# A change to a kernel

A Trainium2 kernel in raw Bass. Each change is traced through the code before it is run; then its result is given, and at the end why.

## The inputs

From the reference program:

~~~python
kernel_name = 'mk_cond_resid_d4_seqx_r4_8ca259'
~~~

The reference program's inputs, by name, type and shape:

~~~text
x: float32 [64, 64, 512]
itok_B_0_3: int32 [64]
itok_B_0_6: int32 [64]
itok_B_0_7: int32 [64]
itok_B_1_198: int32 [64]
L0_cond_W_base: float32 [512, 512]
L0_cond_Wt: float32 [512, 512]
L0_cond_A: float32 [4, 16, 512]
L0_cond_B_w: float32 [4, 512, 16]
L0_cond_Wp: float32 [512, 512]
L0_cond_scaling: float32 [4]
L1_cond_W: float32 [512, 512]
L1_cond_A: float32 [8, 16, 512]
L1_cond_Bm: float32 [8, 512, 16]
L1_cond_scalings: float32 [8]
L2_cond_weights: float32 [8, 64, 64]
L3_cond_weights: float32 [200, 64, 64]
~~~

## The kernel

This version passes the check below. Parts that the changes do not touch are left out, as marked.

~~~python
from contextlib import ExitStack
import concourse.bass as bass
from concourse import mybir
ALU = mybir.AluOpType
ACT = mybir.ActivationFunctionType
F32 = mybir.dt.float32
F32R = mybir.dt.float32r
I32 = mybir.dt.int32
PART = 128
BATCH = 64
SEQ = 64
D = 512
RANK = 16
E0 = 4
E1 = 8
E2 = 8
E3 = 200
KC = D // PART
PAIRS = BATCH * SEQ // PART
QUAD = 4
QUADS = PAIRS // QUAD
R0 = E0 * RANK
R1 = E1 * RANK
T0_ROWS = E1 * R0
ZR = 4 * RANK
def p_slot(i):
    return QUAD * (i & 1)
def wait(eng, sem, value):
    if not isinstance(value, int) or value > 0:
        eng.wait_ge(sem, value)
# ... lines 31 to 38 stand in the diff
        ident = sb("ident", [PART, PART])
        ident2 = sb("ident2", [PART, SEQ])
        owner = sb("owner", [PART, E1])
        ids = sb("ids", [PART, 4, BATCH], I32)
        code_part = sb("code_part", [1, 3, BATCH], I32)
        ef_code = sb("ef_code", [1, PAIRS], I32)
        g_code = sb("g_code", [1, QUADS], I32)
# ... lines 46 to 55 stand in the diff
        b1_sb = sb("b1_sb", [PART, E1, KC, RANK])
# ... lines 57 to 93 stand in the diff
        p_ps = ctx.enter_context(nc.psum_tensor("p_ps", [PART, D], F32))
        bank = [y_ps[0][:, 0:D], y_ps[0][:, D:], y_ps[1][:, 0:D], y_ps[1][:, D:],
                o_ps[0][:, :], o_ps[1][:, :], z_ps[:, :], p_ps[:, :]]
# ... lines 97 to 109 stand in the diff
        setup_act = sem("setup_act")
        setup_dve = sem("setup_dve")
        table_out = sem("table_out")
        iota_set, code_step, code_set, rows_set = sem("iota_set"), sem("code_step"), sem("code_set"), sem("rows_set")
        w2_placed = sem("w2_placed")
        p_done, ph_set, pl_set = sem("p_done"), sem("ph_set"), sem("pl_set")
        x_in = [sem(f"x_in{h}") for h in range(2)]
        xh_set, xl_set = sem("xh_set"), sem("xl_set")
        y_done, yh_set, yl_set = sem("y_done"), sem("yh_set"), sem("yl_set")
        rest_set = sem("rest_set")
        u_placed = sem("u_placed")
        z_done, zh_set, zl_set = sem("z_done"), sem("zh_set"), sem("zl_set")
        v_in = [sem(f"v_in{u}") for u in range(QUAD)]
        o_done, o_set = sem("o_done"), sem("o_set")
        o_out = [sem(f"o_out{h}") for h in range(2)]
# ... lines 125 to 151 stand in the diff
                             x_rows[:, bass.ds(QUAD * i + 2 * h, 2), :]).then_inc(x_in[h], 16)
            def store(i, h):
                sp.wait_ge(o_set, QUAD * i + 2 * h + 2)
                sp.dma_start(out_rows[:, bass.ds(QUAD * i + 2 * h, 2), :],
                             o_sb[:, 2 * h:2 * h + 2, :]).then_inc(o_out[h], 16)
            for h in range(2):
                load(0, h)
            sp.wait_ge(code_set, 1)
            def fetch_v(i, u):
                wait(sp, o_done, QUAD * (i - 1) + u + 1)
                code = sp.value_load(ef_code[0:1, bass.ds(QUAD * i + u, 1)], min_val=0, max_val=(E0 * E1) ** 2 - 1)
                for b in range(2):
                    ef = (code >> (5 * b)) & (E0 * E1 - 1)
                    f = (code >> (5 * b + 2)) & (E1 - 1)
                    for part, row in ((0, ef * RANK), (1, f * RANK + T0_ROWS)):
                        to = 32 * b + 16 * part
                        sp.dma_start(v_sel[u][to:to + RANK, :, :].rearrange("p h d -> p (h d)").bitcast(F32),
                                     v_table[bass.ds(row, RANK), :]).then_inc(v_in[u], 16)
            sp.wait_ge(setup_dve, DVE_DONE["v1_low"])
            sp.dma_start(v_table[T0_ROWS:, :],
                         v1_parts[:, :, :].rearrange("p h d -> p (h d)").bitcast(F32)).then_inc(table_out, 16)
            for n in range(E1 // 2):
                sp.wait_ge(setup_dve, DVE_DONE[f"t0_{n}_low"])
# ... lines 175 to 181 stand in the diff
                for h in range(2):
                    if not last:
                        load(i + 1, h)
# ... lines 185 to 189 left out
            with sp.Fori(1, QUADS - 1) as i:
                turn(i)
            turn(QUADS - 1, last=True)
            for h in range(2):
                sp.wait_ge(o_out[h], 16 * QUADS)
        @block.gpsimd
        def _(pool):
            nc.gpsimd.iota(lane[:, :], pattern=[[0, PAIRS]], base=0, channel_multiplier=1).then_inc(iota_set, 1)
            nc.gpsimd.memset(ident[:, :], 0.0).then_inc(ones_set, 1)
            nc.gpsimd.memset(owner[:, :], 1.0).then_inc(ones_set, 1)
            pool.wait_ge(ones_set, 2)
            nc.gpsimd.affine_select(out=ident[:, :], in_=ident[:, :], compare_op=ALU.not_equal, fill=1.0,
                                    base=0, pattern=[[-1, PART]], channel_multiplier=1).then_inc(ident_set, 1)
            nc.gpsimd.affine_select(out=owner[:, :], in_=owner[:, :], compare_op=ALU.is_ge, fill=0.0,
                                    base=0, pattern=[[-RANK, E1]], channel_multiplier=1).then_inc(ones_set, 1)
            pool.wait_ge(ones_set, 3)
            nc.gpsimd.affine_select(out=owner[:, :], in_=owner[:, :], compare_op=ALU.is_ge, fill=0.0,
                                    base=RANK - 1, pattern=[[RANK, E1]], channel_multiplier=-1).then_inc(ident_set, 1)
            for t in w2_diag:
# ... lines 209 to 222 stand in the diff
                    for part, e in ((0, (code >> (5 * b)) & (E0 - 1)), (1, ((code >> (5 * b + 2)) & (E1 - 1)) + E0)):
                        col = 32 * b + 16 * part
                        nc.gpsimd.tensor_copy(
# ... lines 226 to 233 stand in the diff
                for u in range(QUAD):
                    if not (last and u >= 2):
                        pool.wait_ge(z_done, QUAD * i + u + 1)
                        place_u(i + (u + 2) // QUAD, (u + 2) % QUAD)
            turn(0)
            with pool.Fori(1, QUADS - 1) as i:
                turn(i)
# ... lines 241 to 252 stand in the diff
            def read(name, dst, src):
# ... lines 254 to 277 stand in the diff
                wait(act, y_done, QUAD * i + u - 1)
                nc.scalar.activation(xh[u % 2][:, :], x_raw[:, u, :], ACT.Copy).then_inc(xh_set, 1)
            def high_y(i, u):
# ... lines 281 to 283 left out
                nc.scalar.activation(yh[u % 2][:, :, :],
                                     y_ps[u % 2][:, :].rearrange("p (k h t) -> p h k t", k=KC, h=2)[:, 0],
                                     ACT.Copy).then_inc(yh_set, 1)
            def high_p(i):
                act.wait_ge(p_done, i + 1)
                wait(act, y_done, QUAD * (i - 1))
                for b in range(2):
                    rows = slice(SEQ * b, SEQ * b + SEQ)
                    nc.scalar.activation(p_mix[rows, bass.ds(p_slot(i), QUAD), 0, rows],
                                         p_ps[rows, 0:QUAD * SEQ].rearrange("p (n d) -> p n d", d=SEQ),
                                         ACT.Copy).then_inc(ph_set, 1)
            def copy_out(i, u):
                act.wait_ge(o_done, QUAD * i + u + 1)
                wait(act, o_out[u // 2], 16 * i)
                nc.scalar.activation(o_sb[:, u, :], o_ps[u % 2][:, :], ACT.Copy).then_inc(o_set, 1)
            def step(i, u, last):
# ... lines 300 to 304 left out
                for b in range(2):
                    rows, toks = slice(ZR // 2 * b, ZR // 2 * b + ZR // 2), slice(SEQ * b, SEQ * b + SEQ)
                    nc.scalar.activation(zh[u % 2][rows, toks], z_ps[rows, toks], ACT.Copy).then_inc(zh_set, 1)
                if not (last and u >= QUAD - 2):
                    split_x(i, u + 2)
# ... lines 310 to 319 stand in the diff
            with act.Fori(1, QUADS - 1) as i:
                for u in range(QUAD):
                    step(i, u, False)
# ... lines 323 to 325 left out
        def _(dve):
            def link(ins):
                steps[0] += 1
# ... lines 329 to 334 stand in the diff
                half = slice(SEQ * b, SEQ * b + SEQ)
                link(nc.vector.tensor_scalar(lane64[half, :], lane[half, :], float(-SEQ * b), None, ALU.add))
                last = nc.vector.scalar_tensor_tensor(
                    out=w3_rows[half, :], in0=ids[half, 3, :].rearrange("p (j b) -> p b j", b=2)[:, b],
                    scalar=float(SEQ), in1=lane64[half, :], op0=ALU.mult, op1=ALU.add)
# ... lines 340 to 342 left out
            link(nc.vector.scalar_tensor_tensor(out=code_part[:, 0, :], in0=ids[0:1, 1, :], scalar=float(E0),
                                                in1=ids[0:1, 0, :], op0=ALU.mult, op1=ALU.add))
            ef = code_part[:, 0, :].rearrange("p (j b) -> p b j", b=2)
            link(nc.vector.scalar_tensor_tensor(out=ef_code[:, :], in0=ef[:, 1], scalar=float(E0 * E1),
                                                in1=ef[:, 0], op0=ALU.mult, op1=ALU.add))
            src, n, step_of = ids[0:1, 2, :], BATCH // 2, float(E2)
            for to in (code_part[:, 1, 0:BATCH // 2], code_part[:, 2, 0:BATCH // 4], g_code[:, :]):
                two = src.rearrange("p (j b) -> p b j", b=2)
                last = nc.vector.scalar_tensor_tensor(out=to, in0=two[:, 1], scalar=step_of, in1=two[:, 0],
                                                      op0=ALU.mult, op1=ALU.add)
                src, step_of = to, step_of * step_of
                if to.shape[1] > QUADS:
# ... lines 355 to 418 stand in the diff
                wait(dve, y_done, QUAD * i + u - 1)
                nc.vector.tensor_tensor(xl[u % 2][:, :], x_raw[:, u, :], xh[u % 2][:, :].bitcast(F32),
                                        ALU.subtract).then_inc(xl_set, 1)
            def low_y(i, u):
# ... lines 423 to 426 left out
                rest = y_rest[u % 2][:, :].rearrange("p (k t) -> p k t", k=KC)
                nc.vector.tensor_tensor(rest, y[:, 0], yh[u % 2][:, :, :].bitcast(F32),
                                        ALU.subtract).then_inc(rest_set, 1)
                dve.wait_ge(rest_set, QUAD * i + u + 1)
                nc.vector.tensor_tensor(yl[u % 2][:, :, :], y[:, 1], rest, ALU.add).then_inc(yl_set, 1)
            def low_p(i):
                dve.wait_ge(ph_set, 2 * (i + 1))
                wait(dve, y_done, QUAD * (i - 1))
                for b in range(2):
                    rows = slice(SEQ * b, SEQ * b + SEQ)
                    now = p_mix[rows, bass.ds(p_slot(i), QUAD), :, rows].rearrange("p n h d -> p h n d")
                    nc.vector.tensor_tensor(now[:, 1],
                                            p_ps[rows, 0:QUAD * SEQ].rearrange("p (n d) -> p n d", d=SEQ),
# ... lines 440 to 446 stand in the diff
            def place_w2(i):
                wait(dve, p_done, i)
                code = dve.value_load(g_code[0:1, bass.ds(i, 1)], min_val=0, max_val=E2 ** (2 * QUAD) - 1)
                for u in range(QUAD):
                    for b in range(2):
                        g = (code >> (3 * (2 * u + b))) & (E2 - 1)
                        rows = slice(SEQ * b, SEQ * b + SEQ)
                        nc.vector.tensor_copy(w2_diag[u][rows, rows],
                                              w2T[rows, bass.ds(g, 1), :].rearrange("p a c -> p (a c)")
                                              ).then_inc(w2_placed, 1)
            def step(i, u, last):
# ... lines 458 to 464 left out
                for b in range(2):
                    rows, toks = slice(ZR // 2 * b, ZR // 2 * b + ZR // 2), slice(SEQ * b, SEQ * b + SEQ)
                    nc.vector.tensor_tensor(zl[u % 2][rows, toks], z_ps[rows, toks],
                                            zh[u % 2][rows, toks].bitcast(F32), ALU.subtract).then_inc(zl_set, 1)
                if not (last and u >= QUAD - 2):
                    split_x(i, u + 2)
                if u == 1 and not last:
# ... lines 472 to 482 stand in the diff
            with dve.Fori(1, QUADS - 1) as i:
                for u in range(QUAD):
                    step(i, u, False)
            for u in range(QUAD):
                step(QUADS - 1, u, True)
# ... lines 488 to 504 stand in the diff
                                               w1_sb[:, o, PART * k:PART * k + PART], ident[:, :])
                last.then_inc(setup_ps, 1)
            pe.wait_ge(wp_in, 16)
            for s in range(KC):
                for o in range(KC):
                    last = nc.tensor.transpose(bank_of(f"wpT_{s}")[:, PART * o:PART * o + PART],
                                               wp_sb[:, o, s::KC], ident[:, :])
                last.then_inc(setup_ps, 1)
            pe.wait_ge(a1_in, 16)
            free_bank("a1T")
            for k in range(KC):
# ... lines 516 to 584 stand in the diff
                wait(pe, pl_set, 2 * i)
                for u in range(QUAD):
                    last = mm(p_ps[:, SEQ * u:SEQ * u + SEQ], w2_diag[u][:, :],
                              w3_all[:, bass.ds(QUAD * i + u, 1), :].rearrange("p a d -> p (a d)"), True, True)
                last.then_inc(p_done, 1)
            def mix(i, u):
                i, u = i + u // QUAD, u % QUAD
                pe.wait_ge(xl_set, QUAD * i + u + 1)
                wait(pe, yl_set, QUAD * i + u - 1)
                if u == 0:
                    pe.wait_ge(pl_set, 2 * (i + 1))
                both = p_mix[:, bass.ds(p_slot(i) + u, 1), :, :].rearrange("p a h d -> p (a h d)")
                for k in range(KC):
                    at = 2 * PART * k
                    cols = slice(PART * k, PART * k + PART)
                    mm(y_ps[u % 2][:, at:at + 2 * PART], xh[u % 2][:, cols], both, True, False)
                    last = mm(y_ps[u % 2][:, at:at + PART], xl[u % 2][:, cols],
                              p_mix[:, bass.ds(p_slot(i) + u, 1), 0, :].rearrange("p a d -> p (a d)"), False, True)
                last.then_inc(y_done, 1)
            def step(i, u, last):
                if u == 1 and not last:
                    token_mix(i + 1)
                if not (last and u == QUAD - 1):
                    mix(i, u + 1)
# ... lines 609 to 612 left out
                z = z_ps[0:ZR, 0:PART]
                for k in range(KC):
                    mm(z, u_sel[n][:, 0, k, :], yh[n][:, k, :], k == 0, False)
                    mm(z, u_sel[n][:, 0, k, :], yl[n][:, k, :], False, False)
                    done = mm(z, u_sel[n][:, 1, k, :], yh[n][:, k, :], False, k == KC - 1)
# ... lines 618 to 634 stand in the diff
                for u in range(QUAD):
                    step(i, u, False)
# ... lines 637 to 656 left out
~~~

## The check

Each version is built for the chip and then run in the instruction-level simulator with its race detector on. The run must end, and the outputs must be finite and agree with the reference within bounds. A version can fail by a data race, a semaphore race, a deadlock, NaN or inf, wrong values, a read of memory that it has not written, or a refusal by the build. The simulator fills memory that was never written with NaN and refuses most reads of bytes that still belong to an earlier tile.

## Change 1, to the kernel above

~~~diff
--- before.py
+++ after.py
@@ -31,8 +31,8 @@
 def build(nc, x, e0_ids, e1_ids, e2_ids, e3_ids, w_base, w_t, a0, b0, w_p, s0, w1, a1, b1, s1, w2, w3, out):
     ctx = ExitStack()
     with ctx:
-        def sb(name, shape, dt=F32):
-            return ctx.enter_context(nc.sbuf_tensor(name, shape, dt))
+        def sb(name, shape, dt=F32, of=ctx):
+            return of.enter_context(nc.sbuf_tensor(name, shape, dt))
         def sem(name):
             return ctx.enter_context(nc.semaphore(name))
         v_table = nc.dram_tensor("v_table", [T0_ROWS + R1, 2 * D], F32, kind="Internal").ap()
@@ -46,10 +46,33 @@
         lane = sb("lane", [PART, PAIRS], I32)
         lane64 = sb("lane64", [PART, PAIRS], I32)
         w3_rows = sb("w3_rows", [PART, PAIRS], I32)
-        wb_sb = sb("wb_sb", [PART, KC, D])
-        wt_sb = sb("wt_sb", [PART, KC, D])
-        wp_sb = sb("wp_sb", [PART, KC, D])
-        w1_sb = sb("w1_sb", [PART, KC, D])
+        first = ExitStack()
+        w1_sb = sb("w1_sb", [PART, KC, D], of=first)
+        wp_sb = sb("wp_sb", [PART, KC, D], of=first)
+        first.close()
+        t0_parts = sb("t0_parts", [PART, E1 // 2, 2, D], F32R, of=first)
+        first.close()
+        o_sb = sb("o_sb", [PART, QUAD, D])
+        yh = [sb(f"yh{n}", [PART, KC, PART], F32R) for n in range(2)]
+        yl = [sb(f"yl{n}", [PART, KC, PART], F32R) for n in range(2)]
+        second = ExitStack()
+        wb_sb = sb("wb_sb", [PART, KC, D], of=second)
+        wt_sb = sb("wt_sb", [PART, KC, D], of=second)
+        second.close()
+        xh = [sb(f"xh{n}", [PART, D], F32R) for n in range(2)]
+        xl = [sb(f"xl{n}", [PART, D], F32R) for n in range(2)]
+        y_rest = [sb(f"y_rest{n}", [PART, D]) for n in range(2)]
+        u_sel = [sb(f"u_sel{n}", [PART, 2, KC, ZR], F32R) for n in range(2)]
+        third = ExitStack()
+        wpT = sb("wpT", [PART, 2, KC, D], F32R, of=third)
+        third.close()
+        g01 = sb("g01", [PART, 2, KC, D], F32R)
+        fourth = ExitStack()
+        wt = sb("wt", [PART, 2, KC, D], F32R, of=fourth)
+        fourth.close()
+        v_sel = [sb(f"v_sel{u}", [PART, 2, D], F32R) for u in range(QUAD)]
+        wb = sb("wb", [PART, 2, KC, D], F32R)
+        g1 = sb("g1", [PART, 2, KC, D], F32R)
         a0_sb = sb("a0_sb", [R0, D])
         a1_sb = sb("a1_sb", [PART, D])
         b0_sb = sb("b0_sb", [PART, E0, KC, RANK])
@@ -57,37 +80,29 @@
         s0_sb = sb("s0_sb", [PART, E0])
         s1_sb = sb("s1_sb", [PART, E1])
         w2_sb = sb("w2_sb", [PART, E2 // 2, SEQ])
-        b0_by = sb("b0_by", [PART, KC, E0, RANK])
+        b0_by = sb("b0_by", [PART, 2, KC, E0, RANK], F32R)
+        b0_now = sb("b0_now", [PART, KC, E0, RANK])
         b1_by = sb("b1_by", [PART, KC, E1, RANK])
-        g1 = sb("g1", [PART, KC, D])
-        wpT = sb("wpT", [PART, KC, D])
-        a0T = sb("a0T", [PART, KC, R0])
-        a1T = sb("a1T", [PART, KC, R1])
-        v0T = sb("v0T", [PART, KC, 2, R0])
+        a0T = sb("a0T", [PART, 2, KC, R0], F32R)
+        a1T = sb("a1T", [PART, 2, KC, R1], F32R)
+        v0 = sb("v0", [R0, D])
+        v0T = sb("v0T", [PART, 2, KC, 2, R0], F32R)
+        u0T = sb("u0T", [R0, D])
+        gu1T = sb("gu1T", [PART, D])
         v1 = sb("v1", [PART, D])
         v1_parts = sb("v1_parts", [PART, 2, D], F32R)
-        cross = sb("cross", [PART, E1, R0])
+        cross_all = sb("cross_all", [PART, E1, R0])
+        cross = sb("cross", [PART, 2, E1, R0], F32R)
         v0g1 = sb("v0g1", [PART, D])
         t0_sum = sb("t0_sum", [PART, 2, D])
-        t0_parts = sb("t0_parts", [PART, E1 // 2, 2, D], F32R)
-        gh = sb("gh", [PART, KC, D], F32R)
-        gl = sb("gl", [PART, KC, D], F32R)
         u_tab = sb("u_tab", [PART, 2, KC, E0 + E1, RANK], F32R)
         w2T = sb("w2T", [PART, E2, SEQ])
         w3_all = sb("w3_all", [PART, PAIRS, SEQ])
         p_mix = sb("p_mix", [PART, 2 * QUAD, 2, PART], F32R)
         w2_diag = [sb(f"w2_diag{u}", [PART, PART]) for u in range(QUAD)]
         x_raw = sb("x_raw", [PART, QUAD, D])
-        xh = [sb(f"xh{n}", [PART, D], F32R) for n in range(2)]
-        xl = [sb(f"xl{n}", [PART, D], F32R) for n in range(2)]
-        yh = [sb(f"yh{n}", [PART, KC, PART], F32R) for n in range(2)]
-        yl = [sb(f"yl{n}", [PART, KC, PART], F32R) for n in range(2)]
-        y_rest = [sb(f"y_rest{n}", [PART, D]) for n in range(2)]
-        u_sel = [sb(f"u_sel{n}", [PART, 2, KC, ZR], F32R) for n in range(2)]
         zh = [sb(f"zh{n}", [PART, PART], F32R) for n in range(2)]
         zl = [sb(f"zl{n}", [PART, PART], F32R) for n in range(2)]
-        v_sel = [sb(f"v_sel{u}", [PART, 2, D], F32R) for u in range(QUAD)]
-        o_sb = sb("o_sb", [PART, QUAD, D])
         y_ps = [ctx.enter_context(nc.psum_tensor(f"y_ps{n}", [PART, 2 * D], F32)) for n in range(2)]
         o_ps = [ctx.enter_context(nc.psum_tensor(f"o_ps{n}", [PART, D], F32)) for n in range(2)]
         z_ps = ctx.enter_context(nc.psum_tensor("z_ps", [PART, D], F32))
@@ -97,13 +112,13 @@
         ones_set = sem("ones_set")
         ident_set = sem("ident_set")
         ident2_set = sem("ident2_set")
-        zero_set = sem("zero_set")
+        zero_set, v_zero = sem("zero_set"), sem("v_zero")
         ids_in = sem("ids_in")
         a1_in, w1_in, wb_in = sem("a1_in"), sem("w1_in"), sem("wb_in")
         a0_in, wt_in, wp_in = sem("a0_in"), sem("wt_in"), sem("wp_in")
         b0_in, b1_in, w2_in = sem("b0_in"), sem("b1_in"), sem("w2_in")
-        w3_in = sem("w3_in")
-        wb_plus = sem("wb_plus")
+        w3_in = [sem(f"w3_in{n}") for n in range(2)]
+        w1_plus, wb_plus = sem("w1_plus"), sem("wb_plus")
         b_scaled = sem("b_scaled")
         w3_plus = sem("w3_plus")
         setup_ps = sem("setup_ps")
@@ -125,27 +140,30 @@
         x_rows = x.rearrange("(n b) s d -> n (b s) d", b=2).rearrange("n p d -> p n d")
         out_rows = out.rearrange("(n b) s d -> n (b s) d", b=2).rearrange("n p d -> p n d")
         w3_flat = w3.rearrange("e c d -> (e c) d")
-        ORDER = ["g1_0", "g1_1", "g1_2", "g1_3", "wpT_0", "wpT_1", "wpT_2", "wpT_3",
-                 "a1T", "v1", "v0T", "cross", "v0g1", "t0_0", "t0_1", "t0_2", "t0_3",
-                 "w2T", "a0T", "u0", "gu1", "g01_0", "g01_1", "g01_2", "g01_3"]
-        ACT_STEPS = ["g1_0", "g1_1", "g1_2", "g1_3", "wpT_0", "wpT_1", "wpT_2", "wpT_3",
-                     "a1T", "v1", "v1_high", "v0g1", "t0_0_high", "t0_1_high", "t0_2_high", "t0_3_high",
-                     "u0", "gu1", "g01_0", "g01_1", "g01_2", "g01_3"]
-        DVE_STEPS = ["g1_0", "g1_1", "g1_2", "g1_3", "v1_low", "v0T", "cross",
+        ORDER = {"g1_0": 0, "g1_1": 1, "g1_2": 2, "g1_3": 3, "wpT_0": 4, "wpT_1": 5, "wpT_2": 6, "wpT_3": 7,
+                 "a1T": 0, "a0T": 1, "w2T": 2, "v1": 3, "v0": 4, "gu1T": 5, "v0T": 6, "u0T": 7,
+                 "v0g1": 0, "cross": 1, "gu1": 2, "u0": 3, "t0_0": 4, "t0_1": 5, "t0_2": 6, "t0_3": 7,
+                 "g01_0": 4, "g01_1": 5, "g01_2": 6, "g01_3": 2}
+        ACT_STEPS = ["g1_0", "g1_1", "g1_2", "g1_3", "wb_high", "wpT_0", "wpT_1", "wpT_2", "wpT_3",
+                     "a1T", "a0T", "b0_high", "v1", "v1_high", "wt_high", "v0", "gu1T", "v0T", "u0T",
+                     "v0g1", "cross_high", "gu1", "u0", "t0_0_high", "t0_1_high", "t0_2_high", "t0_3_high",
+                     "g01_0", "g01_1", "g01_2", "g01_3"]
+        DVE_STEPS = ["g1_0", "g1_1", "g1_2", "g1_3", "wb_low", "wpT_0", "wpT_1", "wpT_2", "wpT_3",
+                     "a1T", "a0T", "b0_low", "w2T_0", "w2T", "v1_low", "wt_low", "v0T", "cross", "cross_low", "gu1", "u0",
                      "t0_0", "t0_1", "t0_0_low", "t0_2", "t0_1_low", "t0_3", "t0_2_low", "t0_3_low",
-                     "w2T_0", "w2T", "a0T", "u0", "gu1", "g01_0", "g01_1", "g01_2", "g01_3"]
+                     "g01_0", "g01_1", "g01_2", "g01_3"]
         ACT_DONE = {name: n + 1 for n, name in enumerate(ACT_STEPS)}
         DVE_DONE = {name: n + 1 for n, name in enumerate(DVE_STEPS)}
         place = {name: n for n, name in enumerate(ORDER)}
         def bank_of(name):
-            return bank[place[name] % 8]
+            return bank[ORDER[name]]
         block = ctx.enter_context(nc.Block())
         @block.sync
         def _(sp):
             sp.dma_start(w1_sb[:, :, :], w1.rearrange("(c p) d -> p c d", p=PART)).then_inc(w1_in, 16)
             sp.dma_start(wp_sb[:, :, :], w_p.rearrange("(c p) d -> p c d", p=PART)).then_inc(wp_in, 16)
+            sp.dma_start(wb_sb[:, :, :], w_base.rearrange("(c p) d -> p c d", p=PART)).then_inc(wb_in, 16)
             sp.dma_start(wt_sb[:, :, :], w_t.rearrange("(c p) d -> p c d", p=PART)).then_inc(wt_in, 16)
-            sp.dma_start(wb_sb[:, :, :], w_base.rearrange("(c p) d -> p c d", p=PART)).then_inc(wb_in, 16)
             def load(i, h):
                 wait(sp, xl_set, QUAD * (i - 1) + 2 * h + 2)
                 sp.dma_start(x_raw[:, 2 * h:2 * h + 2, :],
@@ -175,7 +193,7 @@
                 sp.dma_start(v_table[PART * n:PART * n + PART, :],
                              t0_parts[:, n, :, :].rearrange("p h d -> p (h d)").bitcast(F32)).then_inc(table_out, 16)
             sp.wait_ge(table_out, 16 * (1 + E1 // 2))
-            sp.wait_ge(zero_set, 13)
+            sp.wait_ge(v_zero, QUAD)
             for u in range(QUAD):
                 fetch_v(0, u)
             def turn(i, last=False):
@@ -209,14 +227,12 @@
                 nc.gpsimd.memset(t[:, :], 0.0).then_inc(zero_set, 1)
             for t in zh + zl:
                 nc.gpsimd.memset(t[:, :].bitcast(F32), 0.0).then_inc(zero_set, 1)
-            for t in v_sel:
-                nc.gpsimd.memset(t[:, :, :].bitcast(F32), 0.0).then_inc(zero_set, 1)
             nc.gpsimd.memset(p_mix[:, :, :, :].bitcast(F32), 0.0).then_inc(zero_set, 1)
             pool.wait_ge(rows_set, 1)
             for j in range(PAIRS):
                 pool.indirect_dma_start(
                     out=w3_all[:, j, :], out_offset=None, in_=w3_flat,
-                    in_offset=bass.IndirectOffsetOnAxis(ap=w3_rows[:, j:j + 1], axis=0)).then_inc(w3_in, 16)
+                    in_offset=bass.IndirectOffsetOnAxis(ap=w3_rows[:, j:j + 1], axis=0)).then_inc(w3_in[min(j // QUAD, 1)], 16)
             def place_u(i, u):
                 code = pool.value_load(ef_code[0:1, bass.ds(QUAD * i + u, 1)], min_val=0, max_val=(E0 * E1) ** 2 - 1)
                 for b in range(2):
@@ -226,8 +242,11 @@
                             u_sel[u % 2][:, :, :, col:col + RANK],
                             u_tab[:, :, :, bass.ds(e, 1), :].rearrange("p h k a r -> p h k (a r)")
                         ).then_inc(u_placed, 1)
+            pool.wait_ge(setup_ps, place["u0T"] + 1)
+            for t in v_sel:
+                nc.gpsimd.memset(t[:, :, :].bitcast(F32), 0.0).then_inc(v_zero, 1)
             pool.wait_ge(code_set, 1)
-            pool.wait_ge(setup_dve, DVE_DONE["gu1"])
+            pool.wait_ge(setup_dve, DVE_DONE["u0"])
             for u in range(2):
                 place_u(0, u)
             def turn(i, last=False):
@@ -241,12 +260,12 @@
             turn(QUADS - 1, last=True)
         @block.scalar
         def _(act):
-            for n, t in enumerate((e0_ids, e1_ids, e2_ids, e3_ids)):
-                act.dma_start(ids[:, n, :], t.partition_broadcast(PART)).then_inc(ids_in, 16)
             act.dma_start(b0_sb[:, :, :, :], b0.rearrange("e (p s) r -> p e s r", s=KC)).then_inc(b0_in, 16)
             act.dma_start(s0_sb[:, :], s0.partition_broadcast(PART)).then_inc(b0_in, 16)
             act.dma_start(b1_sb[:, :, :, :], b1.rearrange("e (p s) r -> p e s r", s=KC)).then_inc(b1_in, 16)
             act.dma_start(s1_sb[:, :], s1.partition_broadcast(PART)).then_inc(b1_in, 16)
+            for n, t in enumerate((e0_ids, e1_ids, e2_ids, e3_ids)):
+                act.dma_start(ids[:, n, :], t.partition_broadcast(PART)).then_inc(ids_in, 16)
             act.dma_start(a1_sb[:, :], a1.rearrange("f r d -> (f r) d")).then_inc(a1_in, 16)
             act.dma_start(a0_sb[:, :], a0.rearrange("e r d -> (e r) d")).then_inc(a0_in, 16)
             act.dma_start(w2_sb[:, :, :], w2.rearrange("(n g) c d -> (g c) n d", g=2)).then_inc(w2_in, 16)
@@ -254,24 +273,36 @@
                 act.wait_ge(setup_ps, place[name] + 1)
                 nc.scalar.activation(dst, src, ACT.Copy).then_inc(setup_act, 1)
             for k in range(KC):
-                read(f"g1_{k}", g1[:, k, :], bank_of(f"g1_{k}"))
-            for k in range(KC):
-                read(f"wpT_{k}", wpT[:, k, :], bank_of(f"wpT_{k}"))
-            read("a1T", a1T[:, :, :].rearrange("p k r -> p (k r)"), bank_of("a1T"))
+                read(f"g1_{k}", g1[:, 0, k, :], bank_of(f"g1_{k}"))
+            act.wait_ge(wb_plus, KC)
+            nc.scalar.activation(wb[:, 0, :, :], wb_sb[:, :, :], ACT.Copy).then_inc(setup_act, 1)
+            for k in range(KC):
+                read(f"wpT_{k}", wpT[:, 0, k, :], bank_of(f"wpT_{k}"))
+            read("a1T", a1T[:, 0, :, :].rearrange("p k r -> p (k r)"), bank_of("a1T"))
+            read("a0T", a0T[:, 0, :, :].rearrange("p k r -> p (k r)"), bank_of("a0T")[:, 0:KC * R0])
+            act.wait_ge(b_scaled, 1)
+            nc.scalar.activation(b0_by[:, 0, :, :, :], b0_now[:, :, :, :], ACT.Copy).then_inc(setup_act, 1)
             read("v1", v1[:, :].rearrange("p (n s) -> p s n", s=KC),
                  bank_of("v1").rearrange("p (s n) -> p s n", s=KC))
             act.wait_ge(setup_act, ACT_DONE["v1"])
             nc.scalar.activation(v1_parts[:, 0, :], v1[:, :], ACT.Copy).then_inc(setup_act, 1)
+            act.wait_ge(wt_in, 16)
+            nc.scalar.activation(wt[:, 0, :, :], wt_sb[:, :, :], ACT.Copy).then_inc(setup_act, 1)
+            read("v0", v0[:, :], bank_of("v0")[0:R0, :])
+            read("gu1T", gu1T[:, :], bank_of("gu1T"))
+            read("v0T", v0T[:, 0, :, :, :], bank_of("v0T")[:, 0:KC * R0].rearrange("p (k r) -> p k r", k=KC)
+                 .unsqueeze(2).to_broadcast([PART, KC, 2, R0]))
+            read("u0T", u0T[:, :], bank_of("u0T")[0:R0, :])
             read("v0g1", v0g1[:, :], bank_of("v0g1"))
+            act.wait_ge(setup_dve, DVE_DONE["cross"])
+            nc.scalar.activation(cross[:, 0, :, :], cross_all[:, :, :], ACT.Copy).then_inc(setup_act, 1)
+            read("gu1", u_tab[:, 0, :, E0:, :].rearrange("p k e r -> p k (e r)"),
+                 bank_of("gu1").rearrange("p (k r) -> p k r", k=KC))
+            read("u0", u_tab[:, 0, :, 0:E0, :].rearrange("p k e r -> p k (e r)"),
+                 bank_of("u0")[:, 0:KC * R0].rearrange("p (k r) -> p k r", k=KC))
             for n in range(E1 // 2):
                 act.wait_ge(setup_dve, DVE_DONE[f"t0_{n}"])
                 nc.scalar.activation(t0_parts[:, n, 0, :], t0_sum[:, n % 2, :], ACT.Copy).then_inc(setup_act, 1)
-            read("u0", u_tab[:, 0, :, 0:E0, :].rearrange("p k e r -> p k (e r)"),
-                 bank_of("u0")[:, 0:KC * R0].rearrange("p (k r) -> p k r", k=KC))
-            read("gu1", u_tab[:, 0, :, E0:, :].rearrange("p k e r -> p k (e r)"),
-                 bank_of("gu1").rearrange("p (k r) -> p k r", k=KC))
-            for k in range(KC):
-                read(f"g01_{k}", gh[:, k, :], bank_of(f"g01_{k}"))
             def split_x(i, u):
                 i, u = i + u // QUAD, u % QUAD
                 act.wait_ge(x_in[u // 2], 16 * (i + 1))
@@ -310,10 +341,14 @@
                 if u == 1 and not last:
                     high_p(i + 1)
                 copy_out(i, u)
-            act.wait_ge(zero_set, 13)
+            act.wait_ge(zero_set, 9)
+            act.wait_ge(setup_dve, DVE_DONE["wt_low"])
             high_p(0)
             split_x(0, 0)
             split_x(0, 1)
+            for k in range(KC):
+                read(f"g01_{k}", g01[:, 0, k, :], bank_of(f"g01_{k}"))
+            act.wait_ge(table_out, 16 * (1 + E1 // 2))
             high_y(0, 0)
             for u in range(QUAD):
                 step(0, u, False)
@@ -329,6 +364,11 @@
                 ins.then_inc(code_step, 1)
                 dve.wait_ge(code_step, steps[0])
             steps = [0]
+            dve.wait_ge(ident_set, 1)
+            dve.wait_ge(w1_in, 16)
+            for k in range(KC):
+                blk = w1_sb[:, k, PART * k:PART * k + PART]
+                nc.vector.tensor_tensor(blk, blk, ident[:, :], ALU.add).then_inc(w1_plus, 1)
             dve.wait_ge(ids_in, 64)
             dve.wait_ge(iota_set, 1)
             for b in range(2):
@@ -355,64 +395,63 @@
                     link(last)
             last.then_inc(code_set, 1)
             dve.wait_ge(ident_set, 2)
-            for b in range(2):
-                half = slice(SEQ * b, SEQ * b + SEQ)
-                nc.vector.tensor_copy(ident2[half, :], ident[half, half]).then_inc(ident2_set, 1)
-            def read(name, dst, src, in1, op):
-                dve.wait_ge(setup_ps, place[name] + 1)
-                nc.vector.tensor_tensor(dst, src, in1, op).then_inc(setup_dve, 1)
-            for k in range(KC):
-                dve.wait_ge(setup_act, ACT_DONE[f"g1_{k}"])
-                blk = slice(PART * k, PART * k + PART)
-                read(f"g1_{k}", g1[:, k, blk], bank_of(f"g1_{k}")[:, blk], ident[:, :], ALU.add)
-            for (b_in, b_sb, b_by, s_sb, n) in ((b0_in, b0_sb, b0_by, s0_sb, E0), (b1_in, b1_sb, b1_by, s1_sb, E1)):
+            for (b_in, b_sb, b_by, s_sb, n) in ((b0_in, b0_sb, b0_now, s0_sb, E0), (b1_in, b1_sb, b1_by, s1_sb, E1)):
                 dve.wait_ge(b_in, 32)
                 nc.vector.tensor_tensor(b_by[:, :, :, :].rearrange("p s e r -> p e s r"), b_sb[:, :, :, :],
                                         s_sb[:, :].unsqueeze(2).unsqueeze(3).to_broadcast([PART, n, KC, RANK]),
                                         ALU.mult).then_inc(b_scaled, 1)
-            dve.wait_ge(setup_act, ACT_DONE["v1_high"])
-            nc.vector.tensor_tensor(v1_parts[:, 1, :], v1[:, :], v1_parts[:, 0, :].bitcast(F32),
-                                    ALU.subtract).then_inc(setup_dve, 1)
-            dve.wait_ge(setup_ps, place["v0T"] + 1)
-            nc.vector.tensor_copy(v0T[:, :, :, :],
-                                  bank_of("v0T")[:, 0:KC * R0].rearrange("p (k r) -> p k r", k=KC).unsqueeze(2)
-                                  .to_broadcast([PART, KC, 2, R0])).then_inc(setup_dve, 1)
-            read("cross", cross[:, :, :], bank_of("cross")[:, 0:R0].unsqueeze(1).to_broadcast([PART, E1, R0]),
-                 owner[:, :].unsqueeze(2).to_broadcast([PART, E1, R0]), ALU.mult)
+            def read(name, dst, src, in1, op):
+                dve.wait_ge(setup_ps, place[name] + 1)
+                nc.vector.tensor_tensor(dst, src, in1, op).then_inc(setup_dve, 1)
+            def low(dst, src, high, ready):
+                dve.wait_ge(setup_act, ACT_DONE[ready])
+                nc.vector.tensor_tensor(dst, src, high.bitcast(F32), ALU.subtract).then_inc(setup_dve, 1)
+            def read_low(name, dst, src, high):
+                dve.wait_ge(setup_act, ACT_DONE[name])
+                read(name, dst, src, high.bitcast(F32), ALU.subtract)
+            for b in range(2):
+                half = slice(SEQ * b, SEQ * b + SEQ)
+                nc.vector.tensor_copy(ident2[half, :], ident[half, half]).then_inc(ident2_set, 1)
+            for k in range(KC):
+                read_low(f"g1_{k}", g1[:, 1, k, :], bank_of(f"g1_{k}"), g1[:, 0, k, :])
             dve.wait_ge(wb_in, 16)
             for k in range(KC):
                 blk = wb_sb[:, k, PART * k:PART * k + PART]
                 nc.vector.tensor_tensor(blk, blk, ident[:, :], ALU.add).then_inc(wb_plus, 1)
+            low(wb[:, 1, :, :], wb_sb[:, :, :], wb[:, 0, :, :], "wb_high")
+            for k in range(KC):
+                read_low(f"wpT_{k}", wpT[:, 1, k, :], bank_of(f"wpT_{k}"), wpT[:, 0, k, :])
+            read_low("a1T", a1T[:, 1, :, :].rearrange("p k r -> p (k r)"), bank_of("a1T"),
+                     a1T[:, 0, :, :].rearrange("p k r -> p (k r)"))
+            read_low("a0T", a0T[:, 1, :, :].rearrange("p k r -> p (k r)"), bank_of("a0T")[:, 0:KC * R0],
+                     a0T[:, 0, :, :].rearrange("p k r -> p (k r)"))
+            low(b0_by[:, 1, :, :, :], b0_now[:, :, :, :], b0_by[:, 0, :, :, :], "b0_high")
+            w2_bank = bank_of("w2T")[0:SEQ, :].rearrange("p (g c) -> p g c", c=SEQ)
+            eye = ident[0:SEQ, 0:SEQ].unsqueeze(1).to_broadcast([SEQ, E2, SEQ])
+            for b in range(2):
+                read("w2T", w2T[SEQ * b:SEQ * b + SEQ, :, :], w2_bank, eye, ALU.add)
+            low(v1_parts[:, 1, :], v1[:, :], v1_parts[:, 0, :], "v1_high")
+            low(wt[:, 1, :, :], wt_sb[:, :, :], wt[:, 0, :, :], "wt_high")
+            read_low("v0T", v0T[:, 1, :, :, :], bank_of("v0T")[:, 0:KC * R0].rearrange("p (k r) -> p k r", k=KC)
+                     .unsqueeze(2).to_broadcast([PART, KC, 2, R0]), v0T[:, 0, :, :, :])
+            read("cross", cross_all[:, :, :], bank_of("cross")[:, 0:R0].unsqueeze(1).to_broadcast([PART, E1, R0]),
+                 owner[:, :].unsqueeze(2).to_broadcast([PART, E1, R0]), ALU.mult)
+            low(cross[:, 1, :, :], cross_all[:, :, :], cross[:, 0, :, :], "cross_high")
+            read_low("gu1", u_tab[:, 1, :, E0:, :].rearrange("p k e r -> p k (e r)"),
+                     bank_of("gu1").rearrange("p (k r) -> p k r", k=KC),
+                     u_tab[:, 0, :, E0:, :].rearrange("p k e r -> p k (e r)"))
+            read_low("u0", u_tab[:, 1, :, 0:E0, :].rearrange("p k e r -> p k (e r)"),
+                     bank_of("u0")[:, 0:KC * R0].rearrange("p (k r) -> p k r", k=KC),
+                     u_tab[:, 0, :, 0:E0, :].rearrange("p k e r -> p k (e r)"))
             dve.wait_ge(setup_act, ACT_DONE["v0g1"])
-            def t0_low(n):
-                dve.wait_ge(setup_act, ACT_DONE[f"t0_{n}_high"])
-                nc.vector.tensor_tensor(t0_parts[:, n, 1, :], t0_sum[:, n % 2, :],
-                                        t0_parts[:, n, 0, :].bitcast(F32), ALU.subtract).then_inc(setup_dve, 1)
             for n in range(E1 // 2):
                 if n >= 2:
                     dve.wait_ge(setup_dve, DVE_DONE[f"t0_{n - 2}_low"])
                 read(f"t0_{n}", t0_sum[:, n % 2, :], bank_of(f"t0_{n}"), v0g1[:, :], ALU.add)
                 if n > 0:
-                    t0_low(n - 1)
-            t0_low(E1 // 2 - 1)
-            w2_bank = bank_of("w2T")[0:SEQ, :].rearrange("p (g c) -> p g c", c=SEQ)
-            eye = ident[0:SEQ, 0:SEQ].unsqueeze(1).to_broadcast([SEQ, E2, SEQ])
-            for b in range(2):
-                read("w2T", w2T[SEQ * b:SEQ * b + SEQ, :, :], w2_bank, eye, ALU.add)
-            dve.wait_ge(setup_ps, place["a0T"] + 1)
-            nc.vector.tensor_copy(a0T[:, :, :].rearrange("p k r -> p (k r)"),
-                                  bank_of("a0T")[:, 0:KC * R0]).then_inc(setup_dve, 1)
-            dve.wait_ge(setup_act, ACT_DONE["u0"])
-            read("u0", u_tab[:, 1, :, 0:E0, :].rearrange("p k e r -> p k (e r)"),
-                 bank_of("u0")[:, 0:KC * R0].rearrange("p (k r) -> p k r", k=KC),
-                 u_tab[:, 0, :, 0:E0, :].rearrange("p k e r -> p k (e r)").bitcast(F32), ALU.subtract)
-            dve.wait_ge(setup_act, ACT_DONE["gu1"])
-            read("gu1", u_tab[:, 1, :, E0:, :].rearrange("p k e r -> p k (e r)"),
-                 bank_of("gu1").rearrange("p (k r) -> p k r", k=KC),
-                 u_tab[:, 0, :, E0:, :].rearrange("p k e r -> p k (e r)").bitcast(F32), ALU.subtract)
-            for k in range(KC):
-                dve.wait_ge(setup_act, ACT_DONE[f"g01_{k}"])
-                read(f"g01_{k}", gl[:, k, :], bank_of(f"g01_{k}"), gh[:, k, :].bitcast(F32), ALU.subtract)
+                    low(t0_parts[:, n - 1, 1, :], t0_sum[:, (n - 1) % 2, :], t0_parts[:, n - 1, 0, :],
+                        f"t0_{n - 1}_high")
+            low(t0_parts[:, n, 1, :], t0_sum[:, n % 2, :], t0_parts[:, n, 0, :], f"t0_{n}_high")
             def split_x(i, u):
                 i, u = i + u // QUAD, u % QUAD
                 dve.wait_ge(xh_set, QUAD * i + u + 1)
@@ -440,7 +479,9 @@
                                             now[:, 0].bitcast(F32), ALU.subtract).then_inc(pl_set, 1)
             def add_w3(i):
                 if isinstance(i, int) and i == 0:
-                    dve.wait_ge(w3_in, 16 * PAIRS)
+                    dve.wait_ge(w3_in[0], 16 * QUAD)
+                else:
+                    dve.wait_ge(w3_in[1], 16 * (PAIRS - QUAD))
                 w = w3_all[:, bass.ds(QUAD * i, QUAD), :]
                 nc.vector.tensor_tensor(w, w, ident2[:, :].unsqueeze(1).to_broadcast([PART, QUAD, SEQ]),
                                         ALU.add).then_inc(w3_plus, 1)
@@ -472,11 +513,13 @@
                     low_p(i + 1)
             dve.wait_ge(ident2_set, 2)
             add_w3(0)
-            dve.wait_ge(zero_set, 13)
+            dve.wait_ge(zero_set, 9)
             place_w2(0)
             low_p(0)
             split_x(0, 0)
             split_x(0, 1)
+            for k in range(KC):
+                read_low(f"g01_{k}", g01[:, 1, k, :], bank_of(f"g01_{k}"), g01[:, 0, k, :])
             low_y(0, 0)
             for u in range(QUAD):
                 step(0, u, False)
@@ -488,17 +531,22 @@
         @block.tensor
         def _(pe):
             def free_bank(name):
-                n = place[name] - 8
-                if n >= 0:
-                    before = ORDER[n]
-                    if before in ACT_DONE:
-                        pe.wait_ge(setup_act, ACT_DONE[before])
-                    if before in DVE_DONE:
-                        pe.wait_ge(setup_dve, DVE_DONE[before])
+                for before in list(ORDER)[:place[name]]:
+                    if ORDER[before] == ORDER[name]:
+                        last = before
+                if last in ACT_DONE:
+                    pe.wait_ge(setup_act, ACT_DONE[last])
+                if last in DVE_DONE:
+                    pe.wait_ge(setup_dve, DVE_DONE[last])
             def mm(dst, lhsT, rhs, start, stop):
                 return nc.tensor.matmul(dst, lhsT, rhs, start=start, stop=stop)
+            def product(dst, lhsT, rhs, chunks=KC):
+                for k in range(chunks):
+                    for a, b in ((0, 0), (0, 1), (1, 0)):
+                        last = mm(dst, lhsT(a, k), rhs(b, k), k == 0 and a == b == 0, k == chunks - 1 and a == 1)
+                return last
             pe.wait_ge(ident_set, 1)
-            pe.wait_ge(w1_in, 16)
+            pe.wait_ge(w1_plus, KC)
             for k in range(KC):
                 for o in range(KC):
                     last = nc.tensor.transpose(bank_of(f"g1_{k}")[:, PART * o:PART * o + PART],
@@ -516,69 +564,65 @@
                 last = nc.tensor.transpose(bank_of("a1T")[:, PART * k:PART * k + PART],
                                            a1_sb[:, PART * k:PART * k + PART], ident[:, :])
             last.then_inc(setup_ps, 1)
+            pe.wait_ge(a0_in, 16)
+            free_bank("a0T")
+            for k in range(KC):
+                last = nc.tensor.transpose(bank_of("a0T")[:, R0 * k:R0 * k + R0],
+                                           a0_sb[:, PART * k:PART * k + PART], ident[0:R0, 0:R0])
+            last.then_inc(setup_ps, 1)
+            pe.wait_ge(w2_in, 16)
+            free_bank("w2T")
+            for n in range(E2 // 2):
+                last = nc.tensor.transpose(bank_of("w2T")[0:SEQ, PART * n:PART * n + PART],
+                                           w2_sb[:, n, :], ident[:, :])
+            last.then_inc(setup_ps, 1)
             free_bank("v1")
             pe.wait_ge(b_scaled, 2)
             for s in range(KC):
                 last = nc.tensor.transpose(bank_of("v1")[:, PART * s:PART * s + PART],
                                            b1_by[:, s, :, :].rearrange("p e r -> p (e r)"), ident[:, :])
             last.then_inc(setup_ps, 1)
+            free_bank("v0")
+            pe.wait_ge(setup_dve, DVE_DONE["b0_low"])
+            product(bank_of("v0")[0:R0, :], lambda a, s: b0_by[:, a, s, :, :].rearrange("p e r -> p (e r)"),
+                    lambda b, s: wpT[:, b, s, :]).then_inc(setup_ps, 1)
+            free_bank("gu1T")
+            pe.wait_ge(setup_dve, DVE_DONE["a1T"])
+            product(bank_of("gu1T"), lambda a, k: a1T[:, a, k, :], lambda b, k: wb[:, b, k, :]).then_inc(setup_ps, 1)
             free_bank("v0T")
-            pe.wait_ge(setup_act, ACT_DONE["wpT_3"])
-            for t in range(KC):
-                for s in range(KC):
-                    last = mm(bank_of("v0T")[:, R0 * t:R0 * t + R0], wpT[:, s, PART * t:PART * t + PART],
-                              b0_by[:, s, :, :].rearrange("p e r -> p (e r)"), s == 0, s == KC - 1)
+            pe.wait_ge(setup_act, ACT_DONE["v0"])
+            for k in range(KC):
+                last = nc.tensor.transpose(bank_of("v0T")[:, R0 * k:R0 * k + R0],
+                                           v0[:, PART * k:PART * k + PART], ident[0:R0, 0:R0])
             last.then_inc(setup_ps, 1)
+            free_bank("u0T")
+            pe.wait_ge(setup_dve, DVE_DONE["wt_low"])
+            product(bank_of("u0T")[0:R0, :], lambda a, k: a0T[:, a, k, :],
+                    lambda b, k: wt[:, b, k, :]).then_inc(setup_ps, 1)
+            free_bank("v0g1")
             pe.wait_ge(setup_dve, DVE_DONE["v0T"])
-            pe.wait_ge(setup_act, ACT_DONE["a1T"])
+            product(bank_of("v0g1"), lambda a, k: v0T[:, a, k, :, :].rearrange("p t r -> p (t r)"),
+                    lambda b, k: g1[:, b, k, :]).then_inc(setup_ps, 1)
             free_bank("cross")
-            for k in range(KC):
-                last = mm(bank_of("cross")[:, 0:R0], a1T[:, k, :], v0T[:, k, 0, :], k == 0, k == KC - 1)
+            product(bank_of("cross")[:, 0:R0], lambda a, k: a1T[:, a, k, :],
+                    lambda b, k: v0T[:, b, k, 0, :]).then_inc(setup_ps, 1)
+            free_bank("gu1")
+            pe.wait_ge(setup_act, ACT_DONE["gu1T"])
+            for k in range(KC):
+                last = nc.tensor.transpose(bank_of("gu1")[:, PART * k:PART * k + PART],
+                                           gu1T[:, PART * k:PART * k + PART], ident[:, :])
             last.then_inc(setup_ps, 1)
-            free_bank("v0g1")
-            for k in range(KC):
-                last = mm(bank_of("v0g1")[:, :], v0T[:, k, :, :].rearrange("p t r -> p (t r)"), g1[:, k, :],
-                          k == 0, k == KC - 1)
+            free_bank("u0")
+            pe.wait_ge(setup_act, ACT_DONE["u0T"])
+            for k in range(KC):
+                last = nc.tensor.transpose(bank_of("u0")[:, R0 * k:R0 * k + R0],
+                                           u0T[:, PART * k:PART * k + PART], ident[0:R0, 0:R0])
             last.then_inc(setup_ps, 1)
-            pe.wait_ge(setup_dve, DVE_DONE["cross"])
-            pe.wait_ge(setup_act, ACT_DONE["v1"])
+            pe.wait_ge(setup_dve, DVE_DONE["cross_low"])
             for n in range(E1 // 2):
                 free_bank(f"t0_{n}")
-                mm(bank_of(f"t0_{n}")[:, :], cross[:, 2 * n:2 * n + 2, :].rearrange("p f r -> p (f r)"), v1[:, :],
-                   True, True).then_inc(setup_ps, 1)
-            pe.wait_ge(w2_in, 16)
-            free_bank("w2T")
-            for n in range(E2 // 2):
-                last = nc.tensor.transpose(bank_of("w2T")[0:SEQ, PART * n:PART * n + PART],
-                                           w2_sb[:, n, :], ident[:, :])
-            last.then_inc(setup_ps, 1)
-            pe.wait_ge(a0_in, 16)
-            free_bank("a0T")
-            for k in range(KC):
-                last = nc.tensor.transpose(bank_of("a0T")[:, R0 * k:R0 * k + R0],
-                                           a0_sb[:, PART * k:PART * k + PART], ident[0:R0, 0:R0])
-            last.then_inc(setup_ps, 1)
-            pe.wait_ge(wt_in, 16)
-            pe.wait_ge(setup_dve, DVE_DONE["a0T"])
-            free_bank("u0")
-            for t in range(KC):
-                for k in range(KC):
-                    last = mm(bank_of("u0")[:, R0 * t:R0 * t + R0], wt_sb[:, k, PART * t:PART * t + PART],
-                              a0T[:, k, :], k == 0, k == KC - 1)
-            last.then_inc(setup_ps, 1)
-            pe.wait_ge(wb_plus, KC)
-            free_bank("gu1")
-            for t in range(KC):
-                for k in range(KC):
-                    last = mm(bank_of("gu1")[:, PART * t:PART * t + PART], wb_sb[:, k, PART * t:PART * t + PART],
-                              a1T[:, k, :], k == 0, k == KC - 1)
-            last.then_inc(setup_ps, 1)
-            for t in range(KC):
-                free_bank(f"g01_{t}")
-                for k in range(KC):
-                    last = mm(bank_of(f"g01_{t}")[:, :], wb_sb[:, k, PART * t:PART * t + PART], g1[:, k, :],
-                              k == 0, k == KC - 1)
-                last.then_inc(setup_ps, 1)
+                product(bank_of(f"t0_{n}"), lambda a, k: cross[:, a, 2 * n:2 * n + 2, :].rearrange("p f r -> p (f r)"),
+                        lambda b, k: v1_parts[:, b, :], chunks=1).then_inc(setup_ps, 1)
             def token_mix(i):
                 pe.wait_ge(w2_placed, 2 * QUAD * (i + 1))
                 pe.wait_ge(w3_plus, i + 1)
@@ -618,17 +662,22 @@
                 done.then_inc(z_done, 1)
                 wait(pe, o_set, QUAD * i + u - 1)
                 for k in range(KC):
-                    mm(o_ps[n][:, :], yh[n][:, k, :], gh[:, k, :], k == 0, False)
-                    mm(o_ps[n][:, :], yh[n][:, k, :], gl[:, k, :], False, False)
-                    mm(o_ps[n][:, :], yl[n][:, k, :], gh[:, k, :], False, False)
+                    mm(o_ps[n][:, :], yh[n][:, k, :], g01[:, 0, k, :], k == 0, False)
+                    mm(o_ps[n][:, :], yh[n][:, k, :], g01[:, 1, k, :], False, False)
+                    mm(o_ps[n][:, :], yl[n][:, k, :], g01[:, 0, k, :], False, False)
                 pe.wait_ge(zl_set, 2 * (QUAD * i + u + 1))
                 pe.wait_ge(v_in[u], 64 * (i + 1))
                 mm(o_ps[n][:, :], zh[n][:, :], v_sel[u][:, 0, :], False, False)
                 mm(o_ps[n][:, :], zh[n][:, :], v_sel[u][:, 1, :], False, False)
                 mm(o_ps[n][:, :], zl[n][:, :], v_sel[u][:, 0, :], False, True).then_inc(o_done, 1)
+            pe.wait_ge(setup_dve, DVE_DONE["t0_3"])
+            token_mix(0)
+            for t in range(KC):
+                free_bank(f"g01_{t}")
+                product(bank_of(f"g01_{t}"), lambda a, k: wb[:, a, k, PART * t:PART * t + PART],
+                        lambda b, k: g1[:, b, k, :]).then_inc(setup_ps, 1)
+            mix(0, 0)
             pe.wait_ge(setup_dve, DVE_DONE["g01_3"])
-            token_mix(0)
-            mix(0, 0)
             for u in range(QUAD):
                 step(0, u, False)
             with pe.Fori(1, QUADS - 1) as i:
~~~

### Trace

1. The hunks in order.
   - Tensors: `sb` gains `of`, and four stacks are opened, closed and reused. `t0_parts`, then `o_sb`/`yh`/`yl`, lie over `w1_sb`/`wp_sb`. `xh`/`xl`/`y_rest`/`u_sel` lie over `wb_sb`/`wt_sb`, `g01` over `wpT`, and `v_sel` over `wt`. Many setup operands become F32R high/low pairs.
   - Semaphores: `v_zero` and `w1_plus` are new, and `w3_in` becomes two.
   - `ORDER` becomes a name-to-bank dict, and the ACT and DVE step lists change.
   - SP: `wb_sb` loads before `wt_sb`, and SP waits on `v_zero`.
   - Pool: the `v_sel` memset moves later, the `w3_in` split is used, and the `place_u` gate becomes "u0".
   - ACT: DMA order, reads, and a `table_out` wait.
   - DVE: diagonal add on `w1_sb`, `low`/`read_low`, and new order.
   - PE: `free_bank`, `product`, transposed forms of v0, gu1 and u0, and `g01` after `token_mix(0)`.

2. Sizes of the overlays. `w1_sb`+`wp_sb` is 2 x 8 KiB. `t0_parts` is 4·2·512·4 = 16 KiB. `o_sb` 8 + `yh` 4 + `yl` 4 = 16 KiB. `wb_sb`+`wt_sb` is 16 KiB; `xh` 4 + `xl` 4 fall on `wb_sb`, `y_rest` 4 + `u_sel` 4 on `wt_sb`. `wpT`/`g01` and `wt`/`v_sel` are 16 KiB each. Total: about 3.1 KiB small + 96 KiB large + 83 KiB rest = 182 KiB, against about 208 KiB usable in the Trainium skill's SBUF page. It fits, provided a closed stack returns its bytes, which the layout presumes.

3. Do the counters match emission?
   - PE increments `setup_ps` for g1 x4, wpT x4, a1T, a0T, w2T, v1, v0, gu1T, v0T, u0T, v0g1, cross, gu1, u0, t0 x4, g01 x4. That is the dict's order, so `place` gives 0..27 correctly.
   - ACT emits g1 x4, wb_high, wpT x4, a1T, a0T, b0_high, v1, v1_high, wt_high, v0, gu1T, v0T, u0T, v0g1, cross_high, gu1, u0, t0 highs, g01 x4, equal to `ACT_STEPS`.
   - DVE emits g1, wb_low, wpT, a1T, a0T, b0_low, w2T twice, v1_low, wt_low, v0T, cross, cross_low, gu1, u0, then t0_0; t0_1, t0_0_low; t0_2, t0_1_low; t0_3, t0_2_low; t0_3_low, then g01. Equal to `DVE_STEPS`.

4. PSUM bank reuse through `free_bank`. a1T, a0T, w2T, v1 follow g1_0..3 on banks 0..3, waiting for both readers. v0, gu1T, v0T, u0T follow wpT_0..3 on 4..7. v0g1, cross, gu1, u0 follow a1T, a0T, w2T, v1. t0_0..3 follow v0, gu1T, v0T, u0T. g01_0..2 follow t0_0..2, and g01_3 on bank 2 follows gu1. Where ACT and DVE read one bank, `read_low` waits for `ACT_DONE[name]`, so the two reads never overlap there.

5. Banks entering the main loop. `token_mix(0)` writes bank 7, last read as t0_3 by DVE; `pe.wait_ge(setup_dve, DVE_DONE["t0_3"])` precedes it. Could `mix(0, 0)` collide on banks 0 and 1? It waits `xl_set` 1; that DVE write comes after DVE read cross, and it waited `xh_set`, issued after ACT's v0g1. Step(0,0) and step(0,1) touch banks 2 to 6 only after `DVE_DONE["g01_3"]`, itself behind ACT's g01 reads.

6. Is there a write of `t0_parts` while `w1_sb`/`wp_sb` are read? t0_0_high waits for DVE t0_0, which waits `setup_ps` 21; PE transposes of w1 and wp ended at 8. DVE's `w1_plus` adds precede those transposes. No overlap in time.

7. `o_sb`/`yh`/`yl` over `t0_parts`: the outstanding readers are SP's stores to `v_table`. `act.wait_ge(table_out, 16 * (1 + E1 // 2))` asks for 80, the full count of five DMAs, before `high_y(0, 0)`. DVE's `yl` write follows ACT's `yh`, and `copy_out` is later on ACT. Ordered.

8. `xh` over `wb_sb`: ACT waits `DVE_DONE["wt_low"]`, later than wb_low; wb_low waited wb_high. PE no longer reads `wb_sb`. `xl` comes after `xh_set`. `u_sel` over `wt_sb`: Pool waits DVE u0, past wt_low and so past wt_high and `wt_in`. `y_rest` is written by DVE after PE's u0T, which waited wt_low, returned through `setup_ps`.

9. `g01` over `wpT`: PE's v0 product is the last reader; ACT's g01 write waits `setup_ps` 25. `v_sel` over `wt`: the only late reader is u0T, and `pool.wait_ge(setup_ps, place["u0T"] + 1)` covers it. SP waits `v_zero` 4 before `fetch_v`.

10. Zero counts. Pool now increments `zero_set` 4 (`w2_diag`) + 4 (`zh`, `zl`) + 1 (`p_mix`) = 9; ACT and DVE wait 9. `w3_in[0]` gets j = 0..3, 64; `w3_in[1]` gets 28 DMAs, 448 = 16·(32−4). `add_w3(1)`, a middle register trip and `add_w3(7)` all take the else branch. Agreement throughout.

11. Can the new waits form a cycle?
   - DVE's `w1_plus` needs `ident_set` 1 and `w1_in` only.
   - ACT's wb_high needs `wb_plus` 4, which DVE issues after g1_3, which needs only ACT g1_3.
   - PE v0 needs b0_low, which needs ACT b0_high, after ACT a0T, which PE issued earlier.
   - PE v0T needs ACT v0, after wt_high.
   - PE u0T needs wt_low, behind v1_low and w2T, both fed by earlier PE work.
   - ACT cross_high needs DVE cross, which needs only PE cross.
   - ACT `high_p(0)` needs `p_done`; PE needs `place_w2(0)`, after t0_3_low, after ACT t0_3_high, already issued.
   - ACT g01 needs PE g01, issued after `token_mix(0)` without waiting on `high_p`.

   No loop closes.

12. Same-engine read-after-write, which the VectorE page says program order does not make safe. wb_low reads blocks DVE added to, through `wb_plus` to ACT and back. b0_low goes through `b_scaled` 1 and b0_high; cross_low and t0 lows likewise through ACT. `w2T` reaches `place_w2` through PE gu1's bank wait and `setup_ps`. Each has a semaphore path.

13. Arithmetic. Adding I on `w1_sb[:, k, 128k..]` before transposing equals the former add on g1. v0 = b0ᵀ·wpT as [64, 512], then four [64,128] transposes give the old v0T blocks at 64k. u0T and gu1T are transposes of the earlier products, with identities `ident[0:R0, 0:R0]` and `ident`. `product` sums high·high, high·low, low·high; start is only at the first, stop at the last, and with `chunks=1` both still fall once. Each group finishes before another opens in its bank.

14. Operand legality. Matmuls pair F32R with F32R, written as F32R by ACT or DVE; transposes pair F32 `v0`, `u0T`, `gu1T` with F32 `ident`. DVE instructions take one PSUM input at most, and SBUF pairs start at partition 0. Pool touches no PSUM. `v0T`'s three free dims equal the count in the `b_by` multiply.

15. Weighing: no fault was found in counters, banks, overlays or waits. The riskiest new access is `yh` and `o_sb` over `t0_parts` while SP's stores may still read it, closed by `act.wait_ge(table_out, 16 * (1 + E1 // 2))`. Residual doubt lies with the allocator's reuse and the lines left out. The forecast is a pass.

Verdict before the run: it passes the check (chance of passing: 86 in 100).

### Result

The version passed the check.

## Why change 1 passed

A near version failed with a data race:

~~~text
RaceCondition: Single-core race (core 0)
READ(u_tab) without proper synchronization with prior op WRITE(u_tab) which is Activation instruction #34, but this READ is only synchronized with Activation instructions through #33.
Prior Instruction I-1712 : ACT Activation wait:S[setup_ps]>=20 out=[dt.float32r@u_tab_set:[[1536, 128], [192, 4], [1, 64]]] in=[dt.float32@y_ps1_set+512:[[1024, 128], [1, 256]], 0, 1, 0] func=ActivationFunctionType.Copy  update:S[setup_act]++1
Current Instruction I-954 :  PL TensorCopy out=[dt.float32r@u_sel0_set:[[512, 128], [64, 8], [1, 16]]] in=[dt.float32r@u_tab_set:R[Pool_tmp_961][[1536, 128], [192, 8], [1, 16]]]  update:S[u_placed]++1
~~~

From that version to this one:

~~~diff
--- before.py
+++ after.py
@@ -247,5 +247,5 @@
                 nc.gpsimd.memset(t[:, :, :].bitcast(F32), 0.0).then_inc(v_zero, 1)
             pool.wait_ge(code_set, 1)
-            pool.wait_ge(setup_dve, DVE_DONE["gu1"])
+            pool.wait_ge(setup_dve, DVE_DONE["u0"])
             for u in range(2):
                 place_u(0, u)
~~~

The place where the near version broke is the gate before Pool's first `place_u`. The old kernel waited for `DVE_DONE["gu1"]`, and that protected it because its `DVE_STEPS` had "u0" before "gu1", so "gu1" was the last write to `u_tab`. Change 1 swaps the two: DVE and ACT now do "gu1" first, then "u0". The last writer of `u_tab` is therefore the DVE step "u0".

`pool.wait_ge(setup_dve, DVE_DONE["u0"])` follows that swap. DVE's `read_low("u0", ...)` first waits for `ACT_DONE["u0"]`, so one wait covers the high and low halves of both column groups.

The near version kept "gu1". Its message names I-1712, the Activation waiting `S[setup_ps]>=20`, which is `place["u0"] + 1`, and I-954, Pool's TensorCopy out of `u_tab` into `u_sel0`. Pool was synchronized with Activation only through #33, the instruction before the "u0" copy. DVE's "u0" write of the low half was equally unordered by that wait, though the message does not name it.

The rule comes from the message and the code: a wait on a step count covers only the steps up to that one in the new order.

On a chip. No chip run of this version is shown, and a pass in the simulator leaves that open.

The trace in hindsight. The forecast was right. Step 8 cites the deciding gate, "Pool waits DVE u0", but only for `u_sel` over `wt_sb`. No step asks whether every write of `u_tab` precedes Pool's read, though step 3 recounts the swapped order.

Step 14 is false three times. "Matmuls pair F32R with F32R": `token_mix` pairs `w2_diag` with `w3_all`, both F32. "SBUF pairs start at partition 0": `ids[half, 3, :]` and `lane64[half, :]` also start at 64, equal to each other, so one quadrant. "Written as F32R by ACT or DVE" fails for matmul operands such as `u_sel`, which Pool's `tensor_copy` writes, and `v_sel`, which SP's DMA writes through `.bitcast(F32)`.

The recounted 182 KiB, places 0..27, `setup_ps` 21 and 25, 80, 9, 64 and 448 hold. The pass settles step 15's doubts about allocator reuse and left-out lines for the build and the simulator only.

To carry over. When a change reorders the steps behind a counting semaphore, recheck each wait that names one step as the last of several writers, and confirm that it still names the last one for every part that the reader takes.
